# A change to a kernel

A Trainium2 kernel in raw Bass. Each change is traced through the code before it is run; then its result is given, and at the end why.

## The inputs

From the reference program:

~~~python
kernel_name = 'mk_seq_postln_d1_jaxref_r8_3449e5'
~~~

The reference program's inputs, by name, type and shape:

~~~text
L0_attn_x: float32 [2, 1024, 256]
L0_attn_Wq: float32 [256, 256]
L0_attn_Wk: float32 [256, 64]
L0_attn_Wv: float32 [256, 64]
L0_attn_Wo: float32 [256, 256]
L0_ffn_router_w: float32 [8, 256]
L0_ffn_gate_up_proj: float32 [8, 256, 1024]
L0_ffn_down_proj: float32 [8, 512, 256]
L0_ffn_shared_gate_w: float32 [256, 512]
L0_ffn_shared_up_w: float32 [256, 512]
L0_ffn_shared_down_w: float32 [512, 256]
~~~

## The kernel

This version passes the check below. Parts that the changes do not touch are left out, as marked.

~~~python
import concourse.bass as bass
from concourse import mybir
from contextlib import ExitStack
F32 = mybir.dt.float32
BF16 = mybir.dt.bfloat16
I32 = mybir.dt.int32
ALU = mybir.AluOpType
ACT = mybir.ActivationFunctionType
AX = mybir.AxisListType
P = 128
B, T, C = 2, 1024, 256
NTOK = B * T
NH, NG, D = 16, 4, 16
HG = NH // NG
NU = B * NG
E, H, I = 8, 256, 512
KC = C // P
NT = NTOK // P
CH = 512
NCH = NTOK // CH
TPC = CH // P
# ... lines 22 to 28 left out
TH0 = ROW0 + D * len(Q_PART)
# ... lines 30 to 33 left out
SCALE = float(D) ** -0.5
# ... lines 35 to 37 left out
VW = D + 1
VP = 32
# ... lines 40 to 46 left out
def row_max_tiles():
    tiles = []
    for qi in range(NQ):
        w = min(qi + 1, 4) * P
        heads = [[0, 1, 2, 3]] if qi == 0 else [[0, 1], [2], [3]] if qi == 1 else [[h] for h in range(HG)]
        tiles += [(qi, hs[0], len(hs), 0, w, False) for hs in heads]
        if qi >= 4:
            w = (qi - 3) * P
            per = max(1, 4 * P // w) if w != 3 * P else 1
            tiles += [(qi, h, per, 4 * P, w, True) for h in range(0, HG, per)]
    return tiles
def prob_group(s):
    tiles = []
    for j in range(4):
        if s <= j:
            tiles.append((j, 0, j, s, s == 0, s == j))
        else:
            qi, i, at = NQ - 1 - j, s - j - 1, NQ - 2 - 2 * j
            kb = i if i < at else qi if i == at else i - 1
            tiles.append((j, 1, qi, kb, i == 0, s == GROUPS - 1))
    return sorted(tiles, key=lambda tile: tile[2] != tile[3])
def first_tiles(n):
    lots, i = len(JOBS) - FIRST_A, n - FIRST_A
    return range(i * (NA - 1) // lots, (i + 1) * (NA - 1) // lots)
JOBS = [(c, k) for c in (0, 1) for k in (0, 2)] + [(0, 1), (1, 1)] + [(c, k) for c in (2, 3) for k in (0, 2)] + [
    (2, 1), (3, 1)]
NJ = len(JOBS)
DIRECT = 4
FIRST_A, ACT_CASTS = 4, 6
Q_AT, K_AT = (0, (3, 5), 4), (2, (0, 5), 1)
A_TILES = row_max_tiles()
NA = len(A_TILES) + 1
HALF_A = min(t for t, tile in enumerate(A_TILES) if tile[0] >= NQ // 2)
GROUPS = 9
SB = 3
LEAD, AHEAD = 3, 15
# ... lines 83 to 89 stand in the diff
        return u * NA + NA - 1 if last else (u + 1) * NA + LEAD - 1
    if isinstance(u, int) and u == 0:
        return t
    return u * NA + (t - 1 if t < LEAD else t)
def max_stream(u):
    own = [(u, t) for t in range(NA - 1)]
    if u == 0:
        return own
    return own[:LEAD] + [(u - 1, NA - 1)] + own[LEAD:] + ([(u, NA - 1)] if u == NU - 1 else [])
def layer(nc, x_d, xT_d, wq_d, wk_d, wv_d, wo_d, rt_d, gu_d, dn_d, sg_d, su_d, sd_d, cf_d, cb_d, al_d, one_d, zero_d, thq_d, thk_d,
          out_d):
    with ExitStack() as ctx:
        def sb(name, shape, dt=F32):
            return ctx.enter_context(nc.sbuf_tensor(name, shape, dt))
        def sem(name):
# ... lines 105 to 111 stand in the diff
        ps = ctx.enter_context(nc.psum_tensor("ps", [P, 8, 512], F32))
        wgu = sb("wgu", [P, E * KC * 2 * I])
        qk_or_dn = sb("qk_or_dn", [P, E * FC * H])
        qk16 = qk_or_dn[:, :].bitcast(BF16)
        Q6 = [qk16[:, i * HG * T:(i + 1) * HG * T].rearrange("p (h t) -> p h t", h=HG) for i in range(STEP)]
        k_at = STEP * HG * T
        K6 = [qk16[:, k_at + i * T:k_at + (i + 1) * T] for i in range(STEP)]
        wdn = qk_or_dn
        wsg = sb("wsg", [P, KC, I])
        wsu = sb("wsu", [P, KC, I])
        wsd = sb("wsd", [P, FC, H])
        x_all = sb("x_all", [P, NT, C])
        probs = sb("probs", [P, 3 * 4, 512])
        pr2 = probs[:, :, :].rearrange("p a b -> p (a b)")
        xTc = pr2[:, 0:NCH * KC * CH].rearrange("p (c k t) -> p c k t", c=NCH, k=KC)
        x1T = [qk_or_dn[:, 2 * KC * T:3 * KC * T].rearrange("p (k t) -> p k t", k=KC),
               pr2[:, 0:KC * T].rearrange("p (k t) -> p k t", k=KC)]
        rows = sb("rows", [P, NT, C + 1])
        V_all = sb("V_all", [P, NU, NQ, VW])
        Vs = sb("Vs", [P, STEP, NQ, VP])
        yU = sb("yU", [P, 2, 512])
        wq = yU[:, 0, :].rearrange("p (k n) -> p k n", k=KC)
        wkv = yU[:, 1, 0:KC * P].rearrange("p (k n) -> p k n", k=KC)
        wo = sb("wo", [P, KC, C])
        rt = sb("rt", [P, KC, E])
# ... lines 137 to 144 left out
        vT = tmp[NG * D:P, 3840:3840 + CH]
        rest0 = [tmp[:, 2304 + r * CH:2304 + (r + 1) * CH] for r in range(3)]
        yTc = [tmp[:, i * 1024:(i + 1) * 1024].rearrange("p (k t) -> p k t", k=KC) for i in range(3)]
        rdc = [tmp[0:NH, 3072 + i * CH:3072 + (i + 1) * CH] for i in range(2)]
        den = tmp[:, 4096:4096 + 256]
# ... lines 150 to 156 left out
        xsT = [tmp[:, 3584 + i * 256:3584 + (i + 1) * 256].rearrange("p (k t) -> p k t", k=KC) for i in range(2)]
        z = [rows[:, i, 0:C] for i in range(NZ)]
        mx0 = sb("mx0", [P, HG, NQ])
        mx1 = sb("mx1", [P, HG, 4])
        mrest = sb("mrest", [P, HG * NQ])
        mparts = sb("mparts", [P, 3, HG * NQ], BF16)
        mrow = sb("mrow", [3 * HG * NQ, P], BF16)
# ... lines 164 to 183 left out
        after = sb("after", [P, MT, E])
# ... lines 185 to 191 left out
        sel = cf[0:NH, CF_SEL:CF_SEL + P]
# ... lines 193 to 206 left out
        ones = cb[:, CB_ONE:CB_ONE + P]
        s_wq, s_w0, s_x, s_wo, s_wsh, s_wgu, s_wdn = (
            sem(n) for n in ("s_wq", "s_w0", "s_x", "s_wo", "s_wsh", "s_wgu", "s_wdn"))
        s_xT = [sem(f"s_xT{i}") for i in range(NCH)]
        s_prj, s_ph, s_pr, s_pm, s_pl, s_vT, s_vps, s_vev = (
            sem(n) for n in ("s_prj", "s_ph", "s_pr", "s_pm", "s_pl", "s_vT", "s_vps", "s_vev"))
        s_pw = sem("s_pw")
        s_copies, s_kw = sem("s_copies"), sem("s_kw")
        s_dir = [[sem(f"s_dir{i}{c}") for c in range(2)] for i in range(2)]
        s_one, s_seen = [sem(f"s_one{i}") for i in range(STEP)], sem("s_seen")
        s_qk = [sem(f"s_qk{i}") for i in range(STEP)]
        s_vinit, s_vs = sem("s_vinit"), sem("s_vs")
        s_aps, s_amax, s_split, s_mparts, s_mrow = (
# ... lines 220 to 226 stand in the diff
        s_half = sem("s_half")
        s_zero, s_zf = sem("s_zero"), sem("s_zf")
        s_rt, s_oh, s_rank, s_ez, s_score, s_slot, s_xsc = (
            sem(n) for n in ("s_rt", "s_oh", "s_rank", "s_ez", "s_score", "s_slot", "s_xsc"))
        s_sc = sem("s_sc")
        s_g, s_u, s_sg, s_h, s_dn, s_acc = (sem(n) for n in ("s_g", "s_u", "s_sg", "s_h", "s_dn", "s_acc"))
        s_xs = [sem(f"s_xs{i}") for i in range(2)]
        s_et, s_ete, s_eg, s_eu, s_es, s_eh, s_eht, s_ehe, s_ed = (
            sem(n) for n in ("s_et", "s_ete", "s_eg", "s_eu", "s_es", "s_eh", "s_eht", "s_ehe", "s_ed"))
        s_accd, s_tok = (sem(n) for n in ("s_accd", "s_tok"))
        s_zin = [sem(f"s_zin{i}") for i in range(NZ)]
        s_z, s_zst, s_zmv, s_zrs, s_fin = (sem(n) for n in ("s_z", "s_zst", "s_zmv", "s_zrs", "s_fin"))
        s_out = [sem(f"s_out{i}") for i in range(NZ)]
# ... lines 240 to 242 left out
        def a_bank(u, t):
            if u == 0 and t < NA - 1:
                return t % 3
            return (0, 1, 7)[max_index(u, t, u == NU - 1) % 3]
        block = ctx.enter_context(nc.Block())
        @block.sync
        def _(sp):
            def wait_for(sem, value):
                sp.wait_ge(sem, value)
# ... lines 252 to 254 left out
                load_unit_q(u, i)
                load_unit_k(u, i)
            def load_unit_head(u, i):
                sp.dma_start(Q6[i][0:M_ROWS, :, :].rearrange("p h t -> p (h t)"), zero_d).then_inc(s_qk[i], 16)
                sp.dma_start(K6[i][M_ROWS:ROW0, :], al_d[bass.ds(u * AL_ROWS, AL_ROWS), :]).then_inc(s_qk[i], 16)
            def load_unit_q(u, i):
                for s, part in enumerate(Q_PART):
                    r = ROW0 + s * D
                    sp.dma_start(Q6[i][r:r + D, :, :], qparts_d[part, bass.ds(u * HG * D, HG * D), :]
                                 .rearrange("(h d) t -> d h t", h=HG)).then_inc(s_qk[i], 16)
            def load_unit_k(u, i):
                for s, n in K_RUNS:
                    r = ROW0 + s * D
# ... lines 268 to 274 stand in the diff
                n = HG * NQ
                for p in range(3):
# ... lines 277 to 299 stand in the diff
                if more:
# ... lines 301 to 306 stand in the diff
            def load_rows(i):
                sp.dma_start(Q6[i][M_ROWS:ROW0, :, :].rearrange("p h t -> p (h t)"), one_d).then_inc(s_one[i], 16)
                sp.dma_start(K6[i][0:M_ROWS, :], one_d[0:M_ROWS, 0:T]).then_inc(s_one[i], 16)
                sp.dma_start(Q6[i][TH0:KROWS, :, :].rearrange("p h t -> p (h t)"), thq_d).then_inc(s_one[i], 16)
                sp.dma_start(K6[i][TH0:KROWS, :], thk_d).then_inc(s_one[i], 16)
            def direct_q(i, c):
                n = JOBS.index((c, 0))
                if i == 0:
                    sp.wait_ge(s_copies, n + 1)
                    sp.wait_ge(s_pl, n + 1)
                for h in range(HG):
                    r = (i * HG + h) * D
                    sp.dma_start(Q6[i][ROW0:TH0, h, c * CH:(c + 1) * CH],
                                 wide[n][r:r + D, :, :].rearrange("p s t -> p (s t)")).then_inc(s_dir[i][c], 16)
            def direct_k(i, c):
# ... lines 322 to 325 left out
                sp.dma_start(K6[i][ROW0:TH0, c * CH:(c + 1) * CH],
                             wide[n][i * D:(i + 1) * D, :, :].rearrange("p s t -> p (s t)")).then_inc(s_dir[i][c], 16)
            def store_k(c):
                n, r = JOBS.index((c, 2)), slice(2 * D, 4 * D)
# ... lines 330 to 337 left out
            sp.dma_start(wkv[:, :, 0:NG * D], wk_d.rearrange("(k p) n -> p k n", p=P)).then_inc(s_w0, 16)
            sp.dma_start(wkv[:, :, NG * D:P], wv_d.rearrange("(k p) n -> p k n", p=P)).then_inc(s_w0, 16)
# ... lines 340 to 355 left out
            load_rows(2)
            for n in range(DIRECT, NJ):
                sp.wait_ge(s_pl, n + 1)
                c, k = JOBS[n]
                b, col = c // 2, (c % 2) * CH
                if k < 2:
                    r, m, dst = b * NH * D + k * P, P, qparts_d
                else:
                    r, m, dst = b * NG * D, NG * D, kparts_d
                sp.dma_start(dst[:, r:r + m, col:col + CH].rearrange("a r t -> r a t"),
                             parts0[n][0:m, :, :]).then_inc(s_pw, 16)
            max_rows(0, 0)
            sp.wait_ge(s_kw, 64)
# ... lines 369 to 393 stand in the diff
                sp.dma_start(wdn[:, e * FC * H:(e + 1) * FC * H].rearrange("p (f n) -> p f n", f=FC),
                             dn_d[e].rearrange("(f p) n -> p f n", p=P)).then_inc(s_wdn, 16)
            def load_tile(j, k):
                sp.dma_start(xs[k], xs_d[bass.ds(j * P, P), :]).then_inc(s_xs[k], 16)
            acc_t = acc_d[0:NTOK, :].rearrange("(n p) c -> p n c", p=P)
            for c in range(NCH):
                v = slice(c * TPC, (c + 1) * TPC)
                if c == NCH - 1:
                    sp.wait_ge(s_sc, 16 * NT)
                    load_tile(0, 0)
                    load_tile(1, 1)
                sp.wait_ge(s_acc, TPC * (c + 1))
# ... lines 406 to 410 left out
            sp.wait_ge(s_accd, 16 * NCH)
# ... lines 412 to 414 left out
        def _(pe):
            pe.wait_ge(s_wq, 16)
            def job(n):
# ... lines 418 to 423 left out
                for kc in range(KC):
                    w = wq[:, kc, k * P:(k + 1) * P] if k < 2 else wkv[:, kc, :]
                    mm = pe.matmul(ps[:, 4 + n % 4, :], w, xTc[:, c, kc, :], start=kc == 0, stop=kc == KC - 1)
                mm.then_inc(s_prj, 1)
            def values(c):
# ... lines 429 to 431 left out
                for t in range(TPC):
                    mm = pe.transpose(ps[:, 3, t * NG * D:(t + 1) * NG * D], vT[:, t * P:(t + 1) * P],
                                      cf[NG * D:P, CF_ID + NG * D:CF_ID + P])
                mm.then_inc(s_vps, 1)
            def max_tile(u, k, t):
                bank = a_bank(u, t)
                i = max_index(u, t, u == NU - 1)
                if i >= 3:
                    pe.wait_ge(s_amax, i - 2)
                if t == NA - 1:
                    pe.wait_ge(s_mparts, u + 1)
                    pe.transpose(ps[0:3 * HG * NQ, bank, 0:P // 2].bitcast(BF16),
# ... lines 444 to 447 left out
                for i in range(nh):
                    q = Q6[k][0:KROWS, h0 + i, qi * P:(qi + 1) * P]
                    o = ps[:, bank, i * w:(i + 1) * w]
# ... lines 451 to 455 left out
            def score(u, s, p):
                k, i = u % STEP, u * (4 * GROUPS) + 4 * s + p
# ... lines 458 to 465 left out
            def weigh(u, s):
                pe.wait_ge(s_exp, u * (4 * GROUPS) + 4 * s + 4 + SB)
                if s <= 1:
                    pe.wait_ge(s_yev, u * 2 + s + 1)
                if s < GROUPS - 1:
                    pe.wait_ge(s_mask, u * (GROUPS - 1) + s + 1)
                for p, (j, bank, _, kb, begins, ends) in enumerate(prob_group(s)):
                    mm = pe.matmul(ps[32 * j:32 * j + VP, 2 + bank, :], Vs[:, u % STEP, kb, :],
                                   probs[:, 4 * (s % 3) + p, :], start=begins, stop=ends, skip_group_check=True)
                mm.then_inc(s_pv, 1)
            def some(todo, n):
                for v, t in todo[:n]:
                    if t == 0 and v < STEP:
                        pe.wait_ge(s_one[v], 64)
                    if t == 0 and v < 2:
                        for c in range(2):
                            pe.wait_ge(s_dir[v][c], 16 * (HG + 1))
# ... lines 483 to 486 left out
            def step(u):
                todo = max_stream(u + 1)[AHEAD:] if u + 1 < NU else []
                if u + 2 < NU:
                    todo += max_stream(u + 2)[:AHEAD]
                for s in range(1, GROUPS + 1):
                    at = 0
                    for c in ORDER[s - 1]:
                        if c == "M":
                            some(todo, 1)
                        elif c == "W":
                            weigh(u, s - 1)
                        elif s < GROUPS or u + 1 < NU:
                            score(u + s // GROUPS, s % GROUPS, at)
                            at += 1
                assert not todo
            def first_max(n):
                for t in first_tiles(n):
                    if t in (0, HALF_A):
                        pe.wait_ge(s_dir[0][t // HALF_A], 16 * (HG + 1))
                    max_tile(0, 0, t)
            for n in range(NJ):
                if n == 1:
                    pe.wait_ge(s_w0, 16 * 4)
                job(n)
                if n and JOBS[n - 1][1] == 2:
                    values(JOBS[n - 1][0])
                if n == FIRST_A + 1:
                    pe.wait_ge(s_one[0], 64)
                    pe.wait_ge(s_qk[0], qk_count(0))
                if n > FIRST_A:
                    first_max(n - 1)
            first_max(NJ - 1)
            some(max_stream(1)[:AHEAD], AHEAD)
# ... lines 520 to 526 stand in the diff
            def project(n):
                c, t = n // TPC, n % TPC
                at = TPC - 1 - t if c % 2 else t
                if t == 0:
                    pe.wait_ge(s_yn, c + 1)
                if n == NT // 2:
                    pe.wait_ge(s_rt, 1)
                if n >= 2:
                    pe.wait_ge(s_res, n - 1)
                for kc in range(KC):
                    mm = pe.matmul(ps[:, project_bank(n), 0:C], yTc[c % 3][:, kc, at * P:(at + 1) * P], wo[:, kc, :],
                                   start=kc == 0, stop=kc == KC - 1)
# ... lines 539 to 545 stand in the diff
                        mm = pe.transpose(ps[:, turn_bank[c][kc], t * P:(t + 1) * P],
                                          x_all[:, c * TPC + t, kc * P:(kc + 1) * P], idf)
                    mm.then_inc(s_tp, 1)
            def logits(c):
                pe.wait_ge(s_x1T, KC * (c + 1 if c < 2 else NCH))
                for t in range(TPC):
                    at = (c % 2) * TPC + t
                    for kc in range(KC):
                        mm = pe.matmul(ps[:, logit_bank[c // 2], at * E:(at + 1) * E],
                                       x1T[c // 2][:, kc, at * P:(at + 1) * P], rt[:, kc, :],
# ... lines 556 to 562 stand in the diff
                    for c in LAST_ORDER[s - 1]:
                        if c == "S":
                            score(u, s, at)
                            at += 1
                        elif c == "W":
                            weigh(u, s - 1)
                        elif c == "R":
                            spread(spreads)
                            spreads += 1
                        elif c == "P":
# ... lines 573 to 579 stand in the diff
                step(u)
            last_step()
            def gate_up(n):
                c, f = n // FC, n % FC
                if n == 0:
                    pe.wait_ge(s_exp, SB + NU * 4 * GROUPS)
                if n == 1:
                    pe.wait_ge(s_yev, 2 * NU + 2)
                if n >= 2:
                    pe.wait_ge(s_h, n - 1)
                for w, bank, done in ((wsg, 0, s_g), (wsu, 1, s_u)):
                    for kc in range(KC):
                        mm = pe.matmul(ps[:, gate_bank(n) + bank, :], w[:, kc, f * P:(f + 1) * P],
                                       x1T_part(c)[:, kc, :], start=kc == 0, stop=kc == KC - 1)
                    mm.then_inc(done, 1)
            def down(c):
                pe.wait_ge(s_h, FC * (c + 1))
                for t in range(TPC):
                    n = c * TPC + t
                    if n == 0:
                        pe.wait_ge(s_res, NT)
# ... lines 601 to 606 left out
            def rows_T(j):
# ... lines 608 to 611 left out
                for kc in range(KC):
                    mm = pe.transpose(ps[:, 6, kc * P:(kc + 1) * P], xs[k][:, kc * P:(kc + 1) * P], idf)
                mm.then_inc(s_et, 1)
            def rank():
                pe.wait_ge(s_oh, 2)
                flat = oh16[:, :, :].rearrange("p n e -> p (n e)")
                pe.matmul(ps[:, 7, 0:NT * E], tri, flat, start=True, stop=False, skip_group_check=True)
                for n in range(NT - 1):
                    later = ps[:, 7, (n + 1) * E:NT * E].rearrange("p (n e) -> p n e", e=E)
                    pe.matmul(later, ones, oh16[:, n:n + 1, :].broadcast_to([P, NT - 1 - n, E]), start=False,
                              stop=n == NT - 2, skip_group_check=True)
                for n in range(NT):
                    mm = pe.matmul(ps[:, 6, 256:256 + E], ones, oh16[:, n, :], start=n == 0, stop=n == NT - 1)
# ... lines 625 to 641 stand in the diff
            logits(2)
            logits(3)
            gate_up(6)
            rank()
            gate_up(7)
            for c in range(1, NCH):
                if c + 1 < NCH:
                    gate_up(FC * (c + 1))
                    gate_up(FC * (c + 1) + 1)
                else:
                    pe.wait_ge(s_slot, 1)
                    rows_T(0)
                    rows_T(1)
                down(c)
                if c + 1 < NCH:
# ... lines 657 to 659 left out
            def expert_up(j):
# ... lines 661 to 665 left out
                for half_i, done in ((0, s_eg), (1, s_eu)):
                    for kc in range(KC):
                        mm = pe.matmul(ps[:, 2 * (1 - k) + half_i, :], xsT[k][:, kc, :],
                                       wgu[:, bass.ds(e * (KC * 2 * I) + (kc * 2 * I + half_i * I), I)],
                                       start=kc == 0, stop=kc == KC - 1)
# ... lines 671 to 679 left out
            def expert_down(j):
# ... lines 681 to 683 left out
                for f in range(FC):
                    mm = pe.matmul(ps[:, 7, 0:H], ehT[j % 2][:, f, :],
                                   wdn[:, bass.ds(experts[j] * (FC * H) + f * H, H)],
# ... lines 687 to 700 left out
        def _(act):
            def put_values(c):
                act.wait_ge(s_vps, c + 1)
                b = c // 2
                for t in range(TPC):
                    kb = (c % 2) * TPC + t
                    ins = act.activation(V_all[:, b * NG:(b + 1) * NG, kb, 0:D],
                                         ps[:, 3, t * NG * D:(t + 1) * NG * D].rearrange("p (g d) -> p g d", g=NG),
                                         ACT.Copy)
                ins.then_inc(s_vev, 1)
            for n in range(NJ):
                c, k = JOBS[n]
                m = P if k < 2 else NG * D
# ... lines 714 to 723 left out
                if k == 2:
                    if c >= 1:
                        act.wait_ge(s_vps, c)
                    act.activation(vT, ps[NG * D:P, 4 + n % 4, :], ACT.Copy).then_inc(s_vT, 1)
# ... lines 728 to 730 left out
                    act.wait_ge(s_pr, n + 1)
                    act.activation(parts0[n][0:m, 1, :], rest0[n % 3][0:m, :], ACT.Copy).then_inc(s_pm, 1)
            def weights(u, s):
                for p in range(4):
                    act.wait_ge(s_st, u * (4 * GROUPS) + 4 * s + p + 1)
                    if p == 0:
                        act.wait_ge(s_pv, u * GROUPS + s + 1)
                    act.activation(probs[:, 4 * (s % 3) + p, :], ps[:, 4 + (4 * s + p) % SB, :], ACT.Exp, scale=SCALE
                                   ).then_inc(s_exp, 1)
            def copy_turned(c):
                for kc in range(KC):
                    act.wait_ge(s_tp, KC * c + kc + 1)
                    act.activation(x1T_part(c)[:, kc, :], ps[:, turn_bank[c][kc], :], ACT.Copy).then_inc(s_x1T, 1)
# ... lines 744 to 756 stand in the diff
                act.activation(yU[:, 1, :], ps[:, 3, :], ACT.Copy).then_inc(s_yev, 1)
            weights(0, 0)
            for u in range(NU):
                step(u, last=u == NU - 1)
            def odds(b):
                v = slice(b * NT // 2, (b + 1) * NT // 2)
                act.wait_ge(s_rt, ROUTE_OPS * b + 2)
                act.activation(score[:, v], top[:, v], ACT.Exp, scale=-1.0).then_inc(s_ez, 1)
            for n in range(NCH * FC):
                act.wait_ge(s_g, n + 1)
                if n >= 2:
                    act.wait_ge(s_h, n - 1)
                if n == 4:
                    copy_turned(2)
# ... lines 771 to 778 stand in the diff
                k = j % 2
                act.wait_ge(s_et, j + 1)
                if j >= 2:
                    act.wait_ge(s_eu, j - 1)
                act.activation(xsT[k].rearrange("p k t -> p (k t)"), ps[:, 6, 0:C], ACT.Copy).then_inc(s_ete, 1)
                act.activation(tok[:, j:j + 1], xs[k][:, C:C + 1], ACT.Copy).then_inc(s_tok, 1)
            def silu(j):
                k = j % 2
                act.wait_ge(s_eg, j + 1)
                if j >= 2:
                    act.wait_ge(s_eh, j - 1)
                act.activation(esG[k], ps[:, 2 * (1 - k), :], ACT.Silu).then_inc(s_es, 1)
            def hidden_T(j):
# ... lines 792 to 806 left out
        def _(dve):
# ... lines 808 to 813 left out
            for n in range(NJ):
                m = P if JOBS[n][1] < 2 else NG * D
# ... lines 816 to 833 left out
            dve.wait_ge(s_vev, NCH)
# ... lines 835 to 837 left out
            dve.memset(credit[:, 3:4], 0.0).then_inc(s_yst[0], 16)
            dve.memset(credit[:, 4:5], 0.0).then_inc(s_yst[1], 16)
            def split_max(u):
                dve.wait_ge(s_amax, max_index(u, NA - 2) + 1)
                dve.tensor_tensor(mx0[:, :, 4:NQ], mx0[:, :, 4:NQ], mx1[:], ALU.max).then_inc(s_split, 1)
                dve.wait_ge(s_split, u * 4 + 1)
                m = mx0[:, :, :].rearrange("p h q -> p (h q)")
                dve.tensor_scalar(mparts[:, 0, :], m, -1.0, None, ALU.mult).then_inc(s_split, 1)
                dve.wait_ge(s_split, u * 4 + 2)
                dve.scalar_tensor_tensor(mrest[:], m, -1.0, mparts[:, 0, :], ALU.mult, ALU.subtract
                                         ).then_inc(s_split, 1)
                dve.wait_ge(s_split, u * 4 + 3)
                dve.tensor_copy(mparts[:, 1, :], mrest[:]).then_inc(s_split, 1)
                dve.wait_ge(s_split, u * 4 + 4)
                dve.tensor_tensor(mparts[:, 2, :], mrest[:], mparts[:, 1, :], ALU.subtract).then_inc(s_mparts, 1)
            def turned_max(u):
                dve.wait_ge(s_aps, max_index(u, NA - 1, u == NU - 1) + 1)
                if u > 0:
# ... lines 856 to 864 stand in the diff
                    if t == NA - 1:
                        turned_max(v)
                    else:
# ... lines 868 to 887 stand in the diff
            def scale_rows(c):
                dve.wait_ge(s_rstd, c + 1)
                for n in range(c * TPC, (c + 1) * TPC):
                    ins = dve.tensor_scalar(x_all[:, n, :], x_all[:, n, :], mv[:, n, 0:1], rstd[:, n:n + 1],
                                            ALU.subtract, ALU.mult)
                ins.then_inc(s_x1, 1)
            count = [0]
            def chain(ins):
                count[0] += 1
                ins.then_inc(s_rt, 1)
                dve.wait_ge(s_rt, count[0])
            def choose(b):
                v = slice(b * NT // 2, (b + 1) * NT // 2)
# ... lines 901 to 913 left out
            def confidence(b):
                v = slice(b * NT // 2, (b + 1) * NT // 2)
                dve.wait_ge(s_ez, b + 1)
                chain(dve.tensor_scalar(score[:, v], score[:, v], 1.0, None, ALU.add))
                dve.reciprocal(score[:, v], score[:, v]).then_inc(s_score, 1)
            def hidden(n):
# ... lines 920 to 922 left out
                if f == 0 and c >= 2:
                    dve.wait_ge(s_dn, TPC * (c - 1))
                elif f >= 1 and c >= 1:
                    dve.wait_ge(s_dn, TPC * c)
                dve.tensor_tensor(hidden_part(c, f), sG[n % 2], ps[:, gate_bank(n) + 1, :], ALU.mult).then_inc(s_h, 1)
            def accumulate(c):
                for n in range(c * TPC, (c + 1) * TPC):
# ... lines 930 to 943 left out
                chain(dve.tensor_scalar(start[:], start[:], float(P), None, ALU.mult))
                chain(dve.tensor_tensor(place[:], ps[:, 7, 0:NT * E].rearrange("p (n e) -> p n e", e=E),
                                        start[:, :].rearrange("p (o e) -> p o e", o=1).broadcast_to([P, NT, E]), ALU.add))
                chain(dve.tensor_tensor(place[:], place[:], oh[:], ALU.mult))
                chain(dve.tensor_reduce(slotf[:], place[:], AX.X, ALU.add))
                chain(dve.tensor_copy(slot[:], slotf[:]))
                chain(dve.tensor_tensor(after[:], cf[:, CF_J:CF_J + MT].rearrange("p (j o) -> p j o", o=1)
                                        .broadcast_to([P, MT, E]),
                                        end[:, :].rearrange("p (o e) -> p o e", o=1).broadcast_to([P, MT, E]), ALU.is_ge))
                chain(dve.tensor_reduce(etf[:], after[:], AX.X, ALU.add))
                chain(dve.tensor_scalar(etf[:], etf[:], float(E - 1), None, ALU.min))
                dve.tensor_copy(et[:], etf[:]).then_inc(s_slot, 1)
# ... lines 956 to 977 stand in the diff
            hidden(5)
            choose(1)
            confidence(1)
            hidden(6)
            slots()
            hidden(7)
            for c in range(1, NCH):
                if c + 1 < NCH:
                    hidden(FC * (c + 1))
                accumulate(c)
                if c + 1 < NCH:
                    for f in range(1, FC):
# ... lines 990 to 1020 left out
        def _(pool):
            pool.memset(V_all[:, :, :, D:VW], 1.0).then_inc(s_vinit, 1)
            pool.memset(Vs[:], 0.0).then_inc(s_vinit, 1)
            pool.memset(rows[:, :, 0:C], 0.0).then_inc(s_zero, 1)
            for i in range(NZ):
                pool.memset(rows[:, i::NZ, C:C + 1], float(NTOK + i)).then_inc(s_zero, 1)
            pool.memset(half[:], -0.5).then_inc(s_half, 1)
            for n in range(NJ):
                m = P if JOBS[n][1] < 2 else NG * D
# ... lines 1030 to 1037 left out
            pool.wait_ge(s_vev, NCH)
            def values(u, k):
                pool.tensor_copy(Vs[:, k, :, 0:VW], V_all[:, bass.ds(u, 1), :, :].rearrange("p o n d -> p (o n) d")
# ... lines 1041 to 1043 left out
            def load_gate_up(e):
                pool.dma_start(wgu[:, e * KC * 2 * I:(e + 1) * KC * 2 * I].rearrange("p (k n) -> p k n", k=KC),
# ... lines 1046 to 1058 left out
            def zero_slots():
                pool.wait_ge(s_zero, 1 + NZ)
                xs_t = xs_d.rearrange("(n p) c -> p n c", p=P)
                pool.dma_start(xs_t[:, 0:NT, :], rows[:]).then_inc(s_zf, 16)
                pool.dma_start(xs_t[:, NT:MT, :], rows[:, 0:MT - NT, :]).then_inc(s_zf, 16)
                pool.dma_start(acc_d[NTOK:NTOK + NZ, :], rows[0:NZ, 0, 0:C]).then_inc(s_zf, 16)
            zero = pool.to_reg(0.0)
            def mask_probs(u, s):
                pool.wait_ge(s_exp, u * (4 * GROUPS) + 4 * s + 1 + SB)
                tile = probs[:, 4 * (s % 3), :].rearrange("p (h t) -> p h t", h=HG)
                pool.affine_select(tile, tile, [[0, HG], [1, P]], ALU.is_ge, zero, base=0, channel_multiplier=-1
                                   ).then_inc(s_mask, 1)
            def inverse_root(c, done, value, out_sem, n_out):
                v = slice(c * TPC, (c + 1) * TPC)
                pool.wait_ge(done, value)
                pool.tensor_scalar(rstd[:, v], mv[:, v, 1], EPS, None, ALU.add).then_inc(s_half, 1)
                pool.wait_ge(s_half, n_out)
                pool.tensor_tensor(rstd[:, v], rstd[:, v], half[:, v], ALU.pow).then_inc(out_sem, 1)
# ... lines 1077 to 1084 stand in the diff
                    if s == 3 and u == NU - 2:
                        zero_slots()
                    if s in (3, 5) and u == 0:
                        load_half_x(s // 5)
                    if s in (3, 5) and u == 1:
                        load_weights(s // 5)
                    if s in (3, 5) and 2 <= u < NU - 2:
                        load_gate_up(2 * u - 4 + s // 5)
            pool.wait_ge(s_zf, 48)
            pool.tensor_copy(rows[:, :, C], cf[:, CF_TOK:CF_TOK + NT]).then_inc(s_xsc, 1)
            for b in range(B):
                pool.wait_ge(s_score, b + 1)
                for n in range(b * NT // 2, (b + 1) * NT // 2):
                    pool.tensor_scalar(rows[:, n, 0:C], x_all[:, n, :], score[:, n:n + 1], None, ALU.mult
                                       ).then_inc(s_xsc, 1)
                if b == 0:
                    for c in range(2, NCH):
                        inverse_root(c, s_bn, 2 * TPC * (c + 1), s_rstd, c + 2)
            pool.wait_ge(s_slot, 1)
            for n in range(NT):
                pool.wait_ge(s_xsc, n + 2)
                pool.indirect_dma_start(xs_d, bass.IndirectOffsetOnAxis(ap=slot[:, n:n + 1], axis=0), rows[:, n, :],
                                        None).then_inc(s_sc, 16)
            pool.wait_ge(s_sc, 16 * NT)
            pool.wait_ge(s_accd, 16 * NCH)
            def fetch(j):
# ... lines 1111 to 1113 left out
                pool.indirect_dma_start(z[j % NZ], None, acc_d, bass.IndirectOffsetOnAxis(ap=tok[:, j:j + 1], axis=0)
# ... lines 1115 to 1121 left out
            def store(j):
                pool.wait_ge(s_fin, j + 1)
                pool.indirect_dma_start(out_d, bass.IndirectOffsetOnAxis(ap=tok[:, j:j + 1], axis=0), z[j % NZ], None
# ... lines 1125 to 1134 left out
def constants():
# ... lines 1136 to 1139 left out
    cf[0:NH, CF_SEL:CF_SEL + P] = np.arange(P)[None, :] % NH == np.arange(NH)[:, None]
# ... lines 1141 to 1154 left out
    slopes = np.array([base * base ** i for i in range(NG)], np.float32).astype(np.float64)
    rest = np.arange(T)[None, :] * slopes[:, None] / SCALE
    al = np.zeros((NG, AL_ROWS, T), bf16)
# ... lines 1158 to 1160 left out
    al = np.concatenate([al.reshape(NG * AL_ROWS, T)] * B)
    one = np.ones((AL_ROWS, HG * T), bf16)
    zero = np.zeros((M_ROWS, HG * T), bf16)
    at = np.array([t for t in range(T) if t % P and t % SUBS == 0])
    thk = (np.arange(T)[None, :] >= at[:, None]).astype(bf16)
    thq = np.tile(np.where(np.arange(T)[None, :] < at[:, None], -1e37, 0), (1, HG)).astype(bf16)
    return {"cf": cf, "cb": cb, "al": al, "one": one, "zero": zero, "thq": thq, "thk": thk}
def kernel(L0_attn_x, L0_attn_Wq, L0_attn_Wk, L0_attn_Wv, L0_attn_Wo, L0_ffn_router_w, L0_ffn_gate_up_proj,
# ... lines 1169 to 1173 left out
    arrays = {
        "x": x, "xT": np.ascontiguousarray(x.T), "wq": L0_attn_Wq, "wk": L0_attn_Wk, "wv": L0_attn_Wv,
        "wo": np.asarray(L0_attn_Wo).reshape(NH, D, C).transpose(1, 0, 2).reshape(NH * D, C),
# ... lines 1177 to 1182 left out
    aps = [nc.dram_tensor(f"in_{n}", a.shape, mybir.dt.from_np(a.dtype), kind="ExternalInput").ap()
           for n, a in arrays.items()]
    out = nc.dram_tensor("out", (NTOK + NZ, C), F32, kind="ExternalOutput").ap()
    layer(nc, *aps, out)
    r = run_bass_kernel_spmd(nc, [{f"in_{n}": a for n, a in arrays.items()}], core_ids=[0])
    return r.results[0]["out"][:NTOK].reshape(B, T, C)
~~~

## The check

Each version is built for the chip and then run in the instruction-level simulator with its race detector on. The run must end, and the outputs must be finite and agree with the reference within bounds. A version can fail by a data race, a semaphore race, a deadlock, NaN or inf, wrong values, a read of memory that it has not written, or a refusal by the build. The simulator fills memory that was never written with NaN and refuses most reads of bytes that still belong to an earlier tile.

## Change 1, to the kernel above

~~~diff
--- before.py
+++ after.py
@@ -83,7 +83,7 @@
 LONG, SHORT = "SMSMSMWMSM", "SMSMSMWMS"
 ORDER = (SHORT, LONG) * 4 + (SHORT,)
 ROUTE_OPS = 7
-LAST_ORDER = ("SSSWS", "SSSWS", "SRSSWRS", "SPSPSPWPS", "SPSPSPWPS", "SSSWS", "STSSWS", "SLSSWS", "W")
+LAST_ORDER = ("SRSSWRS", "SPSPSWS", "SPSPSWS", "SPSPSWS", "SPSPSWS", "SSTSWS", "SLSSWS", "SSTSWS", "W")
 assert NA % 2 == 0 and GROUPS % STEP == 0 and sum(o.count("M") for o in ORDER) == NA
 def max_index(u, t, last=False):
     if t == NA - 1:
@@ -105,7 +105,7 @@
             return ctx.enter_context(nc.semaphore(name))
         qparts_d = nc.dram_tensor("qparts", [3, NU * HG * D, T], BF16, kind="Internal").ap()
         kparts_d = nc.dram_tensor("kparts", [3, NU * D, T], BF16, kind="Internal").ap()
-        yT_d = nc.dram_tensor("yT", [2, 4, VP, B * NH, P], F32, kind="Internal").ap()
+        yT_d = nc.dram_tensor("yT", [2, B, 4, VP, NH, P], F32, kind="Internal").ap()
         rden_d = nc.dram_tensor("rden", [B, 2, 4, NH, P], F32, kind="Internal").ap()
         xs_d = nc.dram_tensor("xs", [MT * P, C + 1], F32, kind="Internal").ap()
         acc_d = nc.dram_tensor("acc", [NTOK + NZ, C], F32, kind="Internal").ap()
@@ -220,7 +220,7 @@
             sem(n) for n in ("s_aps", "s_amax", "s_split", "s_mparts", "s_mrow"))
         s_st, s_exp, s_mask, s_pv, s_yev = (sem(n) for n in ("s_st", "s_exp", "s_mask", "s_pv", "s_yev"))
         s_yst = [sem(f"s_yst{i}") for i in range(2)]
-        s_den, s_rd, s_rds = sem("s_den"), sem("s_rd"), sem("s_rds")
+        s_den, s_rd, s_rds = sem("s_den"), sem("s_rd"), [sem(f"s_rds{i}") for i in range(NCH)]
         s_ch = [sem(f"s_ch{i}") for i in range(NCH)]
         s_rb, s_yn, s_op, s_res, s_bn, s_rstd, s_x1, s_tp, s_x1T, s_lg = (
             sem(n) for n in ("s_rb", "s_yn", "s_op", "s_res", "s_bn", "s_rstd", "s_x1", "s_tp", "s_x1T", "s_lg"))
@@ -268,7 +268,7 @@
                     sp.dma_start(K6[i][r:r + n * D, :], kparts_d[0:n, bass.ds(u * D, D), :]).then_inc(s_qk[i], 16)
             def store_y(u, bank):
                 wait_for(s_yev, u * 2 + (bank + 1 + 2))
-                sp.dma_start(yT_d[bank].rearrange("j d h t -> (j d) h t")[:, bass.ds(u * HG, HG), :],
+                sp.dma_start(yT_d[bank, u // NG].rearrange("j d h t -> (j d) h t")[:, u % NG * HG:(u % NG + 1) * HG, :],
                              yU[:, bank, :].rearrange("p (h t) -> p h t", h=HG)).then_inc(s_yst[bank], 16)
             def max_rows(u, i, last=False):
                 sp.wait_ge(s_amax, max_index(u, NA - 1, last) + 1)
@@ -277,23 +277,23 @@
                     sp.dma_start(Q6[i][p:p + 1, :, :].rearrange("o h t -> o (h t)")
                                  .rearrange("o (a b) -> o a b", a=n),
                                  mrow[p * n:(p + 1) * n, :]).then_inc(s_mrow, 16)
-            def load_den(b):
-                sp.dma_start(den[:, b * P:(b + 1) * P],
-                             yT_d[:, :, D, b * NH:(b + 1) * NH, :].rearrange("a j h t -> (a j) h t")
-                             ).then_inc(s_den, 16)
-            def store_rden(b):
-                sp.wait_ge(s_rd, b + 1)
-                sp.dma_start(rden_d[b].rearrange("a j h t -> (a j h) t"),
-                             den[:, b * P:(b + 1) * P]).then_inc(s_rds, 16)
-                sp.wait_ge(s_rds, 16 * (b + 1))
+            def load_den(c):
+                b, r = c // 2, c % 2 * TPC * NH
+                sp.dma_start(den[r:r + TPC * NH, b * P:(b + 1) * P],
+                             yT_d[c % 2, b, :, D]).then_inc(s_den, 16)
+            def store_rden(c):
+                b, r = c // 2, c % 2 * TPC * NH
+                sp.wait_ge(s_rd, c + 1)
+                sp.dma_start(rden_d[b, c % 2].rearrange("j h t -> (j h) t"),
+                             den[r:r + TPC * NH, b * P:(b + 1) * P]).then_inc(s_rds[c], 16)
             def load_yT(c):
                 b, n = c // 2, D // KC
                 for kc in range(KC):
-                    for j in range(TPC):
-                        sp.dma_start(yTc[c % 3][:, kc, j * P:(j + 1) * P],
-                                     yT_d[c % 2, j, kc * n:(kc + 1) * n, b * NH:(b + 1) * NH, :]
-                                     ).then_inc(s_ch[c], 16)
+                    sp.dma_start(yTc[c % 3][:, kc, :].rearrange("p (j t) -> p j t", j=TPC),
+                                 yT_d[c % 2, b, :, kc * n:(kc + 1) * n].rearrange("j d h t -> (d h) j t")
+                                 ).then_inc(s_ch[c], 16)
             def load_rden(c):
+                sp.wait_ge(s_rds[c], 16)
                 sp.dma_start(rdc[c % 2].rearrange("h (j t) -> h j t", j=TPC),
                              rden_d[c // 2, c % 2].rearrange("j h t -> h j t")).then_inc(s_ch[c], 16)
             def step(u, k, last=False, more=True):
@@ -301,6 +301,18 @@
                     sp.wait_ge(s_pv, u * GROUPS + 3)
                     load_unit(u + 2, (k + 2) % STEP)
                 store_y(u, 0)
+                if u == NU - 2:
+                    for c in range(2):
+                        store_rden(c)
+                    for c in range(2):
+                        load_rden(c)
+                if last:
+                    sp.wait_ge(s_yst[0], 16 * (NU + 1))
+                    load_den(2)
+                    load_yT(2)
+                    store_rden(2)
+                    sp.wait_ge(s_rb, 1)
+                    load_rden(2)
                 if not last:
                     max_rows(u + 1, (k + 1) % STEP, u == NU - 2)
                 store_y(u, 1)
@@ -369,25 +381,18 @@
             sp.wait_ge(s_pw, 16 * (NJ - DIRECT))
             for u in range(NU):
                 if u == NU - 2:
-                    load_den(0)
+                    for c in range(2):
+                        load_den(c)
                     for c in range(2):
                         load_yT(c)
                 step(u, u % STEP, last=u == NU - 1, more=u + 2 < NU)
-                if u == NU - 2:
-                    store_rden(0)
-                    for c in range(2):
-                        load_rden(c)
-            for i in range(2):
-                sp.wait_ge(s_yst[i], 16 * (NU + 1))
-            load_den(1)
-            load_yT(2)
-            store_rden(1)
-            for c in range(2, NCH):
-                sp.wait_ge(s_rb, c - 1)
-                load_rden(c)
-                if c == 2:
-                    sp.wait_ge(s_op, TPC)
-                    load_yT(3)
+            sp.wait_ge(s_yst[1], 16 * (NU + 1))
+            load_den(3)
+            sp.wait_ge(s_op, TPC)
+            load_yT(3)
+            store_rden(3)
+            sp.wait_ge(s_rb, 2)
+            load_rden(3)
             for e in (0, 1, 2, 3, 6, 7, 4, 5):
                 if e == 4:
                     sp.wait_ge(s_u, 2 * FC)
@@ -520,7 +525,7 @@
             for p in range(4):
                 score(0, 0, p)
             def spread(c):
-                pe.wait_ge(s_ch[c], 16 * (KC * TPC + 1))
+                pe.wait_ge(s_ch[c], 16 * (KC + 1))
                 if c >= 2:
                     pe.wait_ge(s_x1T, KC * 2)
                 pe.matmul(ps[:, spread_bank[c], :], sel, rdc[c % 2], start=True, stop=True).then_inc(s_rb, 1)
@@ -539,7 +544,9 @@
                 mm.then_inc(s_op, 1)
             def turn(c):
                 pe.wait_ge(s_x1, c + 1)
-                if c >= 1:
+                if c == 0:
+                    pe.wait_ge(s_res, 2 * TPC)
+                else:
                     pe.wait_ge(s_x1T, KC * c)
                 for kc in range(KC):
                     for t in range(TPC):
@@ -556,7 +563,7 @@
                                        start=kc == 0, stop=kc == KC - 1)
                 mm.then_inc(s_lg, 1)
             def last_step():
-                u, spreads, projects = NU - 1, 0, 0
+                u, spreads, projects, turns = NU - 1, 0, 0, 0
                 pe.wait_ge(s_wo, 32)
                 for s in range(1, GROUPS + 1):
                     at = 0
@@ -573,7 +580,8 @@
                             project(projects)
                             projects += 1
                         elif c == "T":
-                            turn(0)
+                            turn(turns)
+                            turns += 1
                         else:
                             logits(0)
             for u in range(NU - 1):
@@ -625,17 +633,18 @@
                 mm.then_inc(s_rank, 1)
             pe.wait_ge(s_wsh, 48)
             gate_up(0)
-            turn(1)
             gate_up(1)
             logits(1)
+            spread(2)
             gate_up(2)
+            for n in range(NT // 2, NT - TPC):
+                project(n)
+            spread(3)
             gate_up(3)
-            spread(2)
-            spread(3)
-            for n in range(NT // 2, NT):
+            for n in range(NT - TPC, NT):
                 project(n)
+            turn(2)
             down(0)
-            turn(2)
             gate_up(4)
             turn(3)
             gate_up(5)
@@ -744,13 +753,15 @@
             def step(u, last=False):
                 for s in range(1, GROUPS):
                     weights(u, s)
-                    if last and s == GROUPS - 2:
+                    if last and s == GROUPS - 3:
                         copy_turned(0)
                     if s == 4:
                         act.wait_ge(s_pv, u * GROUPS + 4 + 3)
                         act.wait_ge(s_yst[0], u * 16 + 16)
                         act.activation(yU[:, 0, :], ps[:, 2, :], ACT.Copy).then_inc(s_yev, 1)
-                if not last:
+                if last:
+                    copy_turned(1)
+                else:
                     weights(u + 1, 0)
                 act.wait_ge(s_pv, u * GROUPS + GROUPS + 3)
                 act.wait_ge(s_yst[1], u * 16 + 16)
@@ -771,8 +782,6 @@
                 if n == 5:
                     copy_turned(3)
                 act.activation(sG[n % 2], ps[:, gate_bank(n), :], ACT.Silu).then_inc(s_sg, 1)
-                if n == 0:
-                    copy_turned(1)
                 if n in (1, 5):
                     odds(n // 5)
             def rows_T(j):
@@ -856,9 +865,10 @@
                     dve.wait_ge(s_mrow, u * 48)
                 dve.tensor_copy(mrow[:], ps[0:3 * HG * NQ, a_bank(u, NA - 1), 0:P // 2].bitcast(BF16)
                                 ).then_inc(s_amax, 1)
-            def invert(b):
-                dve.wait_ge(s_den, 16 * (b + 1))
-                dve.reciprocal(den[:, b * P:(b + 1) * P], den[:, b * P:(b + 1) * P]).then_inc(s_rd, 1)
+            def invert(c):
+                r, v = c % 2 * TPC * NH, slice(c // 2 * P, (c // 2 + 1) * P)
+                dve.wait_ge(s_den, 16 * (c + 1 if c >= 2 else 2))
+                dve.reciprocal(den[r:r + TPC * NH, v], den[r:r + TPC * NH, v]).then_inc(s_rd, 1)
             split_max(0)
             for u in range(1, NU):
                 for v, t in max_stream(u):
@@ -868,20 +878,22 @@
                         reduce_tile(v, t)
                         if t == NA - 2:
                             split_max(v)
-                        if u == NU - 1 and t == NA - 9:
-                            invert(0)
+                        if u == NU - 1 and t in (24, 25):
+                            invert(t - 24)
             def normalise(c):
                 dve.wait_ge(s_rb, c + 1)
                 dve.tensor_tensor(yTc[c % 3], yTc[c % 3],
                                   ps[:, spread_bank[c]:spread_bank[c] + 1, :].broadcast_to([P, KC, CH]), ALU.mult
                                   ).then_inc(s_yn, 1)
-            def residual(c):
-                for n in range(c * TPC, (c + 1) * TPC):
+            def residual(c, rows):
+                for n in rows:
                     dve.wait_ge(s_op, n + 1)
                     dve.tensor_tensor(x_all[:, n, :], ps[:, project_bank(n), 0:C], x_all[:, n, :], ALU.add
                                       ).then_inc(s_res, 1)
                     dve.wait_ge(s_res, n + 1)
                     dve.bn_stats(bst[:, n, :], x_all[:, n, :]).then_inc(s_bn, 1)
+                if rows[-1] + 1 < (c + 1) * TPC:
+                    return
                 for i, n in enumerate(range(c * TPC, (c + 1) * TPC)):
                     dve.wait_ge(s_bn, 2 * TPC * c + i + 1)
                     dve.bn_aggr(mv[:, n, :], bst[:, n, :]).then_inc(s_bn, 1)
@@ -956,22 +968,24 @@
             dve.wait_ge(s_x, 32)
             normalise(0)
             normalise(1)
-            residual(0)
-            residual(1)
+            residual(0, range(0, 4))
+            residual(1, range(4, 6))
             scale_rows(0)
+            residual(1, range(6, 8))
             scale_rows(1)
+            invert(2)
             hidden(0)
-            invert(1)
+            invert(3)
             hidden(1)
+            normalise(2)
             choose(0)
             confidence(0)
             hidden(2)
+            residual(2, range(8, 12))
+            normalise(3)
+            scale_rows(2)
             hidden(3)
-            normalise(2)
-            normalise(3)
-            residual(2)
-            residual(3)
-            scale_rows(2)
+            residual(3, range(12, 16))
             scale_rows(3)
             accumulate(0)
             hidden(4)
@@ -1077,8 +1091,9 @@
             for u in range(NU):
                 for s in range(GROUPS - 1):
                     mask_probs(u, s)
-                    if u == NU - 1 and s in (5, 7):
-                        inverse_root(s // 7, s_bn, 2 * TPC * (s // 7 + 1), s_rstd, s // 7 + 2)
+                    if u == NU - 1 and s in (4, 6):
+                        c = s // 2 - 2
+                        inverse_root(c, s_bn, 2 * TPC * (c + 1), s_rstd, c + 2)
                     if s == 1 and u + 2 < NU:
                         pool.wait_ge(s_pv, u * GROUPS + 3)
                         values(u + 2, (u + 2) % STEP)
~~~

### Trace

1. Hunks in order.
- `LAST_ORDER`: new interleave for the last unit.
- `yT_d` becomes `[2, B, 4, VP, NH, P]`; `s_rds` becomes one semaphore per chunk.
- `load_den`, `store_rden`, `load_yT`, `load_rden`: per-chunk DMAs on `den`, `yTc`, `rdc`; `store_y` only takes the new `yT_d` index.
- SP `step`: chunks 0 and 1 finish inside step NU-2, chunk 2 inside the last step; the tail keeps chunk 3.
- PE: `spread` count, `turn(0)` wait, turn counter, new tail order.
- ACT: `copy_turned(0)` and `copy_turned(1)` move earlier.
- DVE: `invert` per chunk, `residual` split, new order. Pool: `inverse_root` at s = 4 and 6.

2. Does `LAST_ORDER` supply the right counts? Strings 1 to 8 hold four S and one W each. R appears twice in string 1. Strings 2 to 5 hold two P each, so projects 0..7. T is in strings 6 and 8, L in 7, and the final W is `weigh(7, 8)`. The counts fit.

3. Are the DRAM views legal and equivalent? `store_y(5, 0)` takes `yT_d[0, 1]`, merges j,d (j stride is 32 times d stride) and slices heads 4:8, giving [128,4,128] against `yU` [128,4,128]. `load_yT` source is [4,8,16,128] turned to `(d h) j t`; d stride 2048 and h stride 128 with 16 heads merge. The result is [128,4,128], partition d*16+h, matching `wo` transposed to D,NH. `load_den` moves [4,16,128] into [64,128], both 8192 elements. The old one moved [8,16,128] into [128,128] with the same kind of shape pair. Row j*16+h agrees with `rden_d[b, c % 2]` flattened as `(j h) t`.

4. Can the shared `s_den` be met early? `load_den(0)` and `(1)` are both in flight, and `invert(0)` waits for 32, the sum of both. `invert(2)` waits for 48. `load_den(3)` comes after `store_rden(2)`, which waits `s_rd` 3, hence after `invert(2)`. `invert(3)` waits for 64. No mixed completion can satisfy a wait.

5. Do the den loads read landed data? At SP u = 6, `store_y(5, bank)` has already waited for an ACT copy that itself waited `s_yst[bank]` >= 96, meaning stores 0..4 landed; chunks 0 and 1 need units 0..3. Chunk 2 waits `s_yst[0]` for 144 and reads only bank 0. Chunk 3 waits `s_yst[1]` for 144. Each `load_rden(c)` waits `s_rds[c]` for 16, so the DRAM round trip is ordered.

6. Does step(6) on SP block the maximum rows of unit 7? It waits `s_rd` 2. `row_max_tiles` gives 39 tiles, so NA = 40. Tiles 24 and 25 are indices 25 and 26 of `max_stream(7)`, the eleventh and twelfth M of PE step 6, around s = 3. They need Q/K of unit 7, loaded in step 5, and nothing from `max_rows(7)`. SP proceeds before `score(7, ...)` at s = 9.

7. Last step, is there a cycle? Projects 0..3 run in strings 2 and 3, so `s_bn` reaches 8 by `residual(0)`. Pool's `inverse_root(0)` follows mask 4. `project(7)` waits `s_res` 6, given by tiles 4 and 5 before `scale_rows(0)`. `residual(1, range(6, 8))` follows. Its aggregates wait 9..12, which stats 4..7 supply. `inverse_root(1)` waits 16 after mask 6, then mask 7 serves W in string 8. `turn(0)` waits `s_x1` 1 and `s_res` 8; `project(7)` is already issued. `copy_turned(0)` follows `weights(7, 6)`, whose scores are all in string 6. L in string 7 waits `s_x1T` 2. `turn(1)` in string 8 needs `s_x1` 2 and `s_x1T` 2; ACT copies it after the last weights. No cycle appears.

8. Does SP holding back `store_y(7, 1)` stall anything? `store_rden(2)` needs `invert(2)`, after `scale_rows(1)`, which depends only on step 7. ACT's second yU copy waits for store 6, issued earlier. SP then reaches `load_den(3)`, and `invert(3)` after `hidden(0)` needs only `gate_up(0)` beside it.

9. Tail. `spread(2)` waits 48 = two yT loads plus one rden. DVE does `normalise(2)`, then `choose(0)`; `project(8)` waits `s_yn` 3 and `s_rt` 1, and `logits(1)` is already issued. `confidence(0)` needs `odds(0)` at ACT n = 1. `gate_up(2)` precedes the projects, so `hidden(2)` can finish and `residual(2)` frees `project(10)`. `spread(3)` needs `load_yT(3)` (`s_op` 4), `s_rd` 4 and `s_rb` 2; all come earlier. `gate_up(3)` waits `s_h` 2. `scale_rows(2)` needs `s_rstd` 3, which needs Pool's `s_score` 1 and `s_bn` 24, both given before it. Then `hidden(3)`, `residual(3)`, `turn(2)`, `down(0)`, `gate_up(4)` and `copy_turned(2)` at n = 4 follow without a cycle.

10. SBUF reuse. `yTc[0]` for chunk 3 waits `s_op` 4; `rdc[0]` waits `s_rb` 1 and `rdc[1]` waits 2. `x1T[0]` covers words 4096..6144 of `qk_or_dn`, which is Q6[2]. Unit 7 uses slot 1, and unit 5 was the last in slot 2. Early `copy_turned(1)` is therefore clear. The `wdn` loads still follow `s_yst[1]` 144.

11. PSUM banks. The tables `spread_bank`, `turn_bank`, `project_bank`, `logit_bank` are left out. `turn(0)` used to inherit `s_res` 8 through `s_x1`, and the new explicit wait restores it. `turn(1)` now runs beside scores in 4..6 and PV in 2,3, so it must lie in 0, 1, 7; its wait on `turn(0)`'s copies suggests shared banks.

12. `turn(2)`: `s_x1` 3 no longer implies `s_res` 16, since `residual(3, ...)` now follows `scale_rows(2)`. Does it overwrite project banks? In the passing code `turn(2)` came after `down(0)` with no wait on `accumulate(0)`, which sat behind `scale_rows(3)`. So turn banks of chunk 2 are disjoint from the banks `down(0)` leaves unread. `down` waits `s_res` NT at n = 0, which ties its banks to the project banks. If the pairs are equal, `turn(2)` is disjoint from both. The printed lines suggest this without proving it. `spread(3)` after `project(11)` is better placed: formerly `project(9)` had no wait on `s_yn` 4, so that bank differs from project banks.

13. Weighing. Semaphore counts, DRAM layout, SBUF reuse and engine order close. The riskiest access is `turn(2)` writing PSUM while `residual(3)` reads; the line that mostly closes it is `down`'s `pe.wait_ge(s_res, NT)` together with the old unguarded order. Second is `turn(1)` among live scores. A race there is the fallback; the forecast is a pass.

Verdict before the run: it passes the check (chance of passing: 75 in 100).

### Result

The version passed the check. It also gave the right result on a Trainium2 chip.

## Why change 1 passed

A near version failed with a semaphore race:

~~~text
SemaphoreRace: SP (I-277) waits for semaphore $149 s_rds >= 16, which can be met by SP (I-273) (incremented it to 16) and also by SP (I-275) (incremented it to 32): on hardware the wait may pass after either.
~~~

From that version to this one:

~~~diff
--- before.py
+++ after.py
@@ -221,5 +221,5 @@
         s_st, s_exp, s_mask, s_pv, s_yev = (sem(n) for n in ("s_st", "s_exp", "s_mask", "s_pv", "s_yev"))
         s_yst = [sem(f"s_yst{i}") for i in range(2)]
-        s_den, s_rd, s_rds = sem("s_den"), sem("s_rd"), sem("s_rds")
+        s_den, s_rd, s_rds = sem("s_den"), sem("s_rd"), [sem(f"s_rds{i}") for i in range(NCH)]
         s_ch = [sem(f"s_ch{i}") for i in range(NCH)]
         s_rb, s_yn, s_op, s_res, s_bn, s_rstd, s_x1, s_tp, s_x1T, s_lg = (
@@ -286,5 +286,5 @@
                 sp.wait_ge(s_rd, c + 1)
                 sp.dma_start(rden_d[b, c % 2].rearrange("j h t -> (j h) t"),
-                             den[r:r + TPC * NH, b * P:(b + 1) * P]).then_inc(s_rds, 16)
+                             den[r:r + TPC * NH, b * P:(b + 1) * P]).then_inc(s_rds[c], 16)
             def load_yT(c):
                 b, n = c // 2, D // KC
@@ -294,5 +294,5 @@
                                  ).then_inc(s_ch[c], 16)
             def load_rden(c):
-                sp.wait_ge(s_rds, 16 * (c + 1))
+                sp.wait_ge(s_rds[c], 16)
                 sp.dma_start(rdc[c % 2].rearrange("h (j t) -> h j t", j=TPC),
                              rden_d[c // 2, c % 2].rearrange("j h t -> h j t")).then_inc(s_ch[c], 16)
~~~

The easiest place to break is the reciprocal's trip through DRAM. The old `store_rden` issued one store and at once ran `sp.wait_ge(s_rds, 16 * (b + 1))`, so only one store was ever in flight. The change removes that wait. In SP's `step` at `u == NU - 2` it issues `store_rden(0)` and `store_rden(1)` back to back, then the two `load_rden`.

The near version kept a single `s_rds`. Its first load waited for 16 while both stores could be in flight. The message says that wait can be met by I-273 and by I-275; the pair is likely `store_rden(0)` and `store_rden(1)`, and I-277 likely `load_rden(0)`. The wait in front of the second store, `sp.wait_ge(s_rd, c + 1)`, orders only DVE's `invert`, not the first store's completion.

The rule comes from the message, and the Trainium skill's page "DMA: Bandwidth & Descriptors" supports it: completion is not FIFO per issuing engine, and two DMAs in flight on one semaphore can fill each other's count. Here `.then_inc(s_rds[c], 16)` and `sp.wait_ge(s_rds[c], 16)` leave each wait exactly one incrementer.

`s_den` stays shared yet holds: chunks 0 and 1 wait for the sum, 32, and `load_den(3)` is issued only after `store_rden(2)` has waited for `invert(2)`.

The trace in hindsight. The deciding step is 5, "Each `load_rden(c)` waits `s_rds[c]` for 16". It names the right line but not the reason: that two stores in flight could meet one shared wait. Step 4 makes that very argument, for `s_den` only.

Step 13 leans too hard on `down`'s `pe.wait_ge(s_res, NT)`. In the new order `turn(2)` stands before `down(0)`, so that wait cannot hold `turn(2)` back; as step 12 uses it, it only hints that `down` and `project` share banks. Before it, `project(15)` has waited only for `s_res` 14.

Steps 11 and 12 rested on left-out bank tables and guessed the banks. The pass settles for the simulator that `turn(1)` and `turn(2)` do not conflict there. The correct chip result agrees but does not prove every timing.

To carry over. When a change lets several DMAs be in flight where a store was formerly waited for at once, check every wait on their semaphore: it must count every increment that is ordered neither after the wait nor after the increments it counts, or each DMA needs its own semaphore.
